# A change to a kernel

A Trainium2 kernel in Tile for eight cores. Each change is traced through the code before it is run; then its result is given, and at the end why.

## The inputs

From the reference program:

~~~python
kernel_name = 'mk_vit_tower_cls_d1_tok_img512_r4_693f46'
~~~

The reference program's inputs, by name, type and shape, before any split over the cores:

~~~text
x: bfloat16 [128, 64, 64, 128]
cls_tok: bfloat16 [1, 1, 128]
L0_tok_conv_w: bfloat16 [3, 3, 1, 128]
L0_tok_conv_b: bfloat16 [128]
L0_attn_W_proj: bfloat16 [128, 128, 4]
L0_attn_W_filt: bfloat16 [128, 128, 3]
L0_ffn_Wg: bfloat16 [128, 8]
L0_ffn_W1: bfloat16 [8, 128, 512]
L0_ffn_b1: bfloat16 [8, 512]
L0_ffn_W2: bfloat16 [8, 512, 128]
L0_ffn_b2: bfloat16 [8, 128]
L0_ffn_ln_g: bfloat16 [128]
L0_ffn_ln_b: bfloat16 [128]
L0_ffn_out_g: bfloat16 [128]
L0_ffn_out_b: bfloat16 [128]
~~~

## The kernel

This version passes the check below.

~~~python
import contextlib
import numpy as np
import concourse.bass as bass
from concourse import mybir
from concourse.libnrt import PhysicalAddress, logical_to_physical_core_id, get_dma_mask_from_physical
BF = mybir.dt.bfloat16
F32 = mybir.dt.float32
U32 = mybir.dt.uint32
ALU = mybir.AluOpType
ACTF = mybir.ActivationFunctionType
EPS = 1e-5
NPAIR = 8
BATCHES = [(0, 1), (2, 3), (4, 5), (6,), (7,)]
XPAIRS = 4
NCTX = 3
NFFN = 6
SHIFT = 0.25
def input_shard_spec():
    return {"x": (("core_a", "core_b", "hbm"), None, None, None)}
def _bf16(a):
    import ml_dtypes
    return np.ascontiguousarray(np.asarray(a, np.float64).astype(np.float32).astype(ml_dtypes.bfloat16))
def _constants():
    R = np.zeros((2, 64, 3, 2, 8))
    for i in range(2):
        for dy in range(3):
            for oy in range(8):
                lo, hi = 8 * oy - 1 + dy, 8 * oy + 6 + dy
                R[i, max(lo, 0):min(hi, 63) + 1, dy, i, oy] = 1.0 / 64
    R = R.reshape(128, 48)
    t = np.arange(64)[:, None]
    w = np.pi * (2 * np.arange(64)[None, :] + 1) / 128
    C, S = np.cos(t * w), np.sin(t * w)
    def blk(m):
        z = np.zeros((128, 128))
        z[:64, :64] = m
        z[64:, 64:] = m
        return z
    fwd = np.stack([blk(C - S), blk(C), blk(-S)], 1)
    inv = np.stack([blk((C - S).T), blk(-S.T), blk(-C.T)], 1) / 64
    half = 64
    tt = np.arange(65)[:, None]
    fr = 10000.0 ** (-np.arange(half) / half)
    phi = tt * fr[None, :]
    pe = np.concatenate([np.sin(phi), np.cos(phi)], 1)
    Gr, Gi = C.T @ pe[:64], -S.T @ pe[:64]
    dup = lambda g: np.concatenate([g, g], 0).T
    G = np.stack([dup(Gr), dup(Gi - Gr), dup(Gr + Gi),
                  np.concatenate([pe[1:], pe[1:]], 0).T,
                  np.repeat(pe[:1], 128, 0).T], 1)
    ident = np.eye(128)[:, None, :]
    cb = np.concatenate([R.reshape(128, 1, 48).reshape(128, 48), ident.reshape(128, 128),
                         fwd.reshape(128, 384), inv.reshape(128, 384)], 1)
    return _bf16(cb), np.ascontiguousarray(G.reshape(128, 640).astype(np.float32))
class Sched:
    CROSS, SAME = 0.2, 0.12
    def __init__(self):
        self.t = dict(PE=0.0, ACT=0.0, DVE=0.0, POOL=0.0, SP=0.0)
        self.written, self.read = {}, {}
        self.streams = []
        self.n = 0
    @staticmethod
    def names(aps):
        return [a if isinstance(a, str) else a.name for a in aps]
    def lag(self, ev, eng):
        t, e = ev
        if e != eng:
            return t + self.CROSS
        return t + (0.0 if e in ("PE", "SP") else self.SAME)
    def earliest(self, op):
        eng = op.eng
        s = self.t[eng]
        for n in op.ins:
            if n in self.written:
                s = max(s, self.lag(self.written[n], eng))
        for n in op.outs:
            if n in self.written:
                s = max(s, self.lag(self.written[n], eng))
            if n in self.read:
                s = max(s, self.lag(self.read[n], eng))
        return s
    def commit(self, op):
        s = self.earliest(op)
        e = s + op.dur
        print('PRED', op.eng, '%.3f %.3f' % (s, op.dur), op.outs[0] if op.outs else '-')
        self.t[op.eng] = e
        for n in op.ins:
            if e > self.read.get(n, (0, ""))[0]:
                self.read[n] = (e, op.eng)
        for n in op.outs:
            self.written[n] = (e, op.eng)
        op.fn()
    def add(self, gen, prio):
        self.streams.append([gen, prio, None, False])
    def step(self, s, value=None):
        try:
            s[2] = s[0].send(value)
        except StopIteration:
            s[2] = None
            self.streams.remove(s)
    def issue(self, s):
        for op in s[2]:
            self.commit(op)
        self.step(s)
    def run(self):
        for s in list(self.streams):
            self.step(s)
        while self.streams:
            moved = True
            while moved:
                moved = False
                for s in list(self.streams):
                    r = s[2]
                    if isinstance(r, Queue) and r.items:
                        self.step(s, r.items.pop(0))
                        moved = True
            best = None
            for s in self.streams:
                r = s[2]
                if isinstance(r, Queue):
                    continue
                if isinstance(r, Alloc):
                    if not r.pool.free:
                        continue
                    est = self.t[r.eng]
                    for n in r.ins:
                        if n in self.written:
                            est = max(est, self.lag(self.written[n], r.eng))
                    f = min(r.pool.free, key=self.free_at)
                    est = max(est, self.free_at(f) + self.CROSS)
                else:
                    est = self.earliest(r[0])
                key = (round(est, 3), s[1])
                if best is None or key < best[0]:
                    best = (key, s)
            assert best is not None, [(type(s[2]).__name__, s[1]) for s in self.streams]
            s = best[1]
            r = s[2]
            if isinstance(r, Alloc):
                f = min(r.pool.free, key=self.free_at)
                r.pool.free.remove(f)
                self.step(s, f)
                assert isinstance(s[2], list)
            self.issue(s)
    def free_at(self, tile):
        n = tile[:].name
        return max(self.read.get(n, (0, ""))[0], self.written.get(n, (0, ""))[0])
class Queue:
    def __init__(self, items=()):
        self.items = list(items)
    def put(self, v):
        self.items.append(v)
class Pool:
    def __init__(self, tiles):
        self.free = list(tiles)
    def put(self, t):
        self.free.append(t)
class Alloc:
    def __init__(self, pool, eng, *ins):
        self.pool, self.eng, self.ins = pool, eng, Sched.names(ins)
class Op:
    def __init__(self, eng, dur, outs, ins, fn):
        self.eng, self.dur, self.fn = eng, dur, fn
        self.outs, self.ins = Sched.names(outs), Sched.names(ins)
def kernel(tc, ins, outs):
    nc = tc.nc
    out = outs[0]
    x = ins["x"]
    cb_np, G_np = _constants()
    cb_d = nc.inline_tensor(cb_np, name="const_bf")
    G_d = nc.inline_tensor(G_np, name="const_g")
    PE, ACT, DVE, POOL, SP = nc.tensor, nc.scalar, nc.vector, nc.gpsimd, nc.sync
    sched = Sched()
    def size(ap):
        n = 1
        for d in ap.shape[1:]:
            n *= d
        return n
    def mm(o, lhsT, rhs, start=True, stop=True, f32=False):
        return Op("PE", max(25, size(rhs) / 1.9 * (4 if f32 else 1)) / 1000, [o], [lhsT, rhs],
                  lambda: PE.matmul(o, lhsT=lhsT, rhs=rhs, start=start, stop=stop))
    def transpose(o, i, ident):
        return Op("PE", 0.07, [o], [i], lambda: PE.transpose(o, i, ident))
    def copy(o, i):
        return [Op("ACT", (51 + 0.833 * size(o)) / 1000, [o], [i], lambda: ACT.copy(out=o, in_=i))]
    def act(o, i, func, **kw):
        return [Op("ACT", (51 + 0.833 * size(o)) / 1000, [o], [i], lambda: ACT.activation(out=o, in_=i, func=func, **kw))]
    def aps(*a):
        return [v for v in a if v is not None and not isinstance(v, (int, float))]
    def dve(name, o, dur=None, reads=(), **kw):
        n = size(o)
        ptr = any(k.startswith("scalar") and v is not None and not isinstance(v, (int, float)) for k, v in kw.items())
        rd = [v for k, v in kw.items() if k in ("in0", "in1", "in_", "in_max", "in_values", "scalar", "scalar1", "scalar2")]
        return [Op("DVE", (65 + 60 * ptr + 1.04 * n) / 1000 if dur is None else dur, [o], aps(*rd), lambda: getattr(DVE, name)(out=o, **kw))]
    def pool(name, o, dur, **kw):
        rd = [v for k, v in kw.items() if k in ("in0", "in1", "in_", "scalar1", "scalar2")]
        return [Op("POOL", dur, [o], aps(*rd), lambda: getattr(POOL, name)(out=o, **kw))]
    with contextlib.ExitStack() as es:
        cpool = es.enter_context(tc.tile_pool(name="const", bufs=1))
        ppool = es.enter_context(tc.tile_pool(name="psum", bufs=1, space=bass.MemoryType.PSUM))
        counter = [0]
        def T(shape, dtype, name):
            return cpool.tile(shape, dtype, name=name)
        def make(n, shape, dtype, name, where=cpool):
            return Pool([where.tile(shape, dtype, name=f"{name}{i}") for i in range(n)])
        ps_s = make(2, [128, 512], F32, "pss", ppool)
        ps_m = make(2, [128, 512], F32, "psm", ppool)
        ps_h = make(2, [128, 512], F32, "psh", ppool)
        ps_o = make(2, [128, 512], F32, "pso", ppool)
        xt = [T([128, 16, 128], BF, f"x{i}") for i in range(4 * XPAIRS)]
        dma = [1.1]
        def moved(tile, nbytes):
            n = tile[:].name
            dma[0] = max(dma[0], sched.read.get(n, (0, ""))[0] + 1.5) + nbytes / 330e3
            sched.written[n] = (dma[0] + 1.6, "SP")
        def load_quarter(p, q):
            t = xt[4 * (p % XPAIRS) + q]
            SP.dma_start(out=t[:], in_=x[2 * p:2 * p + 2, :, 16 * q:16 * q + 16, :].rearrange("i y x c -> (i y) x c"))
            moved(t, 128 * 4096)
        cb = T([128, 944], BF, "cb")
        ACT.dma_start(out=cb[:], in_=cb_d[:, :])
        moved(cb, 128 * 1888)
        for q in range(4):
            load_quarter(0, q)
        Rm = cb[:, 0:48]
        ident = cb[:, 48:176]
        fwd = [cb[:, 176 + 128 * k:176 + 128 * (k + 1)] for k in range(3)]
        inv = [cb[:, 560 + 128 * k:560 + 128 * (k + 1)] for k in range(3)]
        rows = T([11, 128], BF, "rows")
        ACT.dma_start(out=rows[0:9, :], in_=ins["L0_tok_conv_w"].rearrange("a b o c -> (a b o) c"))
        ACT.dma_start(out=rows[9:10, :], in_=ins["L0_ffn_ln_g"].rearrange("(o c) -> o c", o=1))
        ACT.dma_start(out=rows[10:11, :], in_=ins["L0_ffn_ln_b"].rearrange("(o c) -> o c", o=1))
        convb = T([1, 128], BF, "convb")
        ACT.dma_start(out=convb[:], in_=ins["L0_tok_conv_b"].rearrange("(o c) -> o c", o=1))
        ACT.preload_act_table(ACTF.Gelu_apprx_tanh)
        mhalf = T([128, 4], F32, "mhalf")
        POOL.memset(mhalf[:], -0.5)
        S_pool = make(NCTX, [128, 15, 16, 8], BF, "S")
        for st in S_pool.free:
            POOL.memset(st[:, 9:15], 0.0)
        b1r = T([1, 8, 512], BF, "b1r")
        POOL.dma_start(out=b1r[:], in_=ins["L0_ffn_b1"].rearrange("(o e) h -> o e h", o=1))
        Wg = T([128, 8], BF, "Wg")
        POOL.dma_start(out=Wg[:], in_=ins["L0_ffn_Wg"][:, :])
        b2 = T([8, 128], BF, "b2")
        POOL.dma_start(out=b2[:], in_=ins["L0_ffn_b2"][:, :])
        og = T([128, 128], BF, "og")
        POOL.dma_start(out=og[:], in_=ins["L0_ffn_out_g"][:].partition_broadcast(128))
        ob = T([128, 128], BF, "ob")
        POOL.dma_start(out=ob[:], in_=ins["L0_ffn_out_b"][:].partition_broadcast(128))
        iota = T([128, 8], F32, "iota")
        POOL.iota(iota[:], pattern=[[1, 8]], base=0, channel_multiplier=0, allow_small_or_imprecise_dtypes=True)
        sched.t["POOL"] = 7.0
        sched.t["ACT"] = 4.0
        Wf = T([128, 384], BF, "Wf")
        SP.dma_start(out=Wf[:], in_=ins["L0_attn_W_filt"].rearrange("w v s -> w (v s)"))
        moved(Wf, 2 ** 17)
        Wp = T([128, 512], BF, "Wp")
        SP.dma_start(out=Wp[:], in_=ins["L0_attn_W_proj"].rearrange("w v s -> w (v s)"))
        moved(Wp, 2 ** 17)
        clsb = T([128, 128], BF, "clsb")
        SP.dma_start(out=clsb[:], in_=ins["cls_tok"][0, 0, :].partition_broadcast(128))
        moved(clsb, 2 ** 16)
        G = T([128, 5, 128], F32, "G")
        SP.dma_start(out=G[:], in_=G_d[:, :].rearrange("p (f k) -> p f k", f=5))
        moved(G, 128 * 2560)
        W1 = [T([128, 4, 512], BF, f"W1_{g}") for g in range(2)]
        W2 = [T([128, 4, 4, 128], BF, f"W2_{g}") for g in range(2)]
        for g in range(2):
            e0, e1 = 4 * g, 4 * g + 4
            SP.dma_start(out=W1[g][:], in_=ins["L0_ffn_W1"][e0:e1].rearrange("e c h -> c e h"))
            moved(W1[g], 2 ** 19)
        for q in range(4):
            load_quarter(1, q)
        for g in range(2):
            e0, e1 = 4 * g, 4 * g + 4
            SP.dma_start(out=W2[g][:].rearrange("p e k d -> p e (k d)"),
                         in_=ins["L0_ffn_W2"][e0:e1].rearrange("e (p k) d -> p e (k d)", k=4))
            moved(W2[g], 2 ** 19)
        for p in range(2, XPAIRS):
            for q in range(4):
                load_quarter(p, q)
        ones = T([1, 128], BF, "ones")
        DVE.memset(ones[:], 1.0)
        ones_s = T([1, 128], BF, "ones_s")
        DVE.memset(ones_s[:], 1.0 / (128 * SHIFT))
        bgm = T([128, 128], F32, "bgm")
        DVE.memset(bgm[:], 1.0 / 128)
        sched.t["DVE"] = 1.0
        for n, t in ((rows, 4.0), (convb, 5.0), (b1r, 9.0), (Wg, 9.0), (b2, 9.0), (og, 9.0), (ob, 9.0)):
            sched.written[n[:].name] = (t, "SP")
        cols = T([128, 11], F32, "cols")
        lng, lnb = cols[:, 9:10], cols[:, 10:11]
        wk15 = T([128, 5, 3], F32, "wk15")
        diag = [T([128, 9, 128], BF, "diag0"), T([128, 6, 128], BF, "diag1")]
        diag_g = T([128, 128], BF, "diag_g")
        identf = T([128, 128], F32, "identf")
        Ff = T([128, 3, 3, 128], F32, "Ff")
        Ft = T([128, 2, 3, 128], F32, "Ft")
        Wgh = T([128, 2, 8], BF, "Wgh")
        bg = T([128, 1], F32, "bg")
        bgb = T([128, 128], BF, "bgb")
        W1f = [T([128, 512], BF, f"W1f{e}") for e in range(8)]
        Wf32 = T([128, 3, 128], F32, "Wf32")
        Wg32 = T([128, 8], F32, "Wg32")
        Wgf = T([128, 8], F32, "Wgf")
        def dg(k):
            return diag[0][:, k, :] if k < 9 else diag[1][:, k - 9, :]
        def setup_conv():
            tp = yield Alloc(ps_m, "PE", rows[:], cb[:])
            yield [mm(tp[:, 0:11], rows[:, :], ident[0:11, 0:11])]
            yield dve("tensor_copy", cols[:], in_=tp[:, 0:11])
            ps_m.put(tp)
            cw = cols[:, 0:9].rearrange("p (a b) -> p a b", b=3)
            yield dve("tensor_tensor", wk15[:, 1, :], in0=cw[:, :, 0], in1=cw[:, :, 1], op=ALU.add)
            yield dve("tensor_tensor", wk15[:, 2, :], in0=cw[:, :, 1], in1=cw[:, :, 2], op=ALU.add)
            yield dve("tensor_tensor", wk15[:, 0, :], in0=wk15[:, 1, :], in1=cw[:, :, 2], op=ALU.add)
            yield dve("tensor_copy", wk15[:, 3, :], in_=cw[:, :, 0])
            yield dve("tensor_copy", wk15[:, 4, :], in_=cw[:, :, 2])
            for k in range(15):
                yield dve("tensor_scalar", dg(k), dur=0.16, in0=ident, scalar1=wk15[:, k // 3, k % 3:k % 3 + 1], scalar2=None, op0=ALU.mult)
            yield dve("tensor_scalar", diag_g[:], dur=0.16, in0=ident, scalar1=lng, scalar2=None, op0=ALU.mult)
            yield dve("scalar_tensor_tensor", bg[:], in0=lnb, scalar=1.0 / SHIFT, in1=lng, op0=ALU.mult, op1=ALU.subtract)
            yield dve("tensor_scalar", bgm[:], in0=bgm[:], scalar1=bg[:], scalar2=None, op0=ALU.mult)
            yield dve("tensor_copy", bgb[:], in_=bgm[:])
            yield dve("tensor_copy", identf[:], in_=ident)
        def setup_filters():
            yield dve("tensor_copy", Wf32[:], in_=Wf[:].rearrange("w (v s) -> w s v", s=3))
            for f in (4, 3, 0, 1, 2):
                fp = yield Alloc(ps_m, "PE", G[:], Wf32[:])
                yield [mm(fp[:, 0:384], G[:, f, :], Wf32[:].rearrange("p s v -> p (s v)"), f32=True)]
                src = fp[:, 0:384].rearrange("p (s v) -> p s v", s=3)
                yield copy(Ff[:, :, f, :] if f < 3 else Ft[:, f - 3, :, :], src)
                ps_m.put(fp)
        def fold_w1():
            for e in range(8):
                up = yield Alloc(ps_m, "PE", W1[e // 4][:], b1r[:], bgb[:])
                group = [mm(up[:], bgb[:], W1[e // 4][:, e % 4, :], True, False),
                         mm(up[:], ones_s[:], b1r[:, e, :], False, e % 2 == 0)]
                if e % 2:
                    group.append(mm(up[:], diag_g[:], W1[e // 4][:, e % 4, :], False, True))
                yield group
                dst = W1f[e][:].rearrange("c (k p) -> c k p", k=4)
                src = up[:].rearrange("c (p k) -> c k p", k=4)
                if e % 2:
                    yield copy(dst, src)
                else:
                    yield dve("scalar_tensor_tensor", dst, in0=W1[e // 4][:, e % 4, :].rearrange("c (p k) -> c k p", k=4),
                              scalar=lng, in1=src, op0=ALU.mult, op1=ALU.add)
                ps_m.put(up)
                if e == 0:
                    yield dve("tensor_copy", Wg32[:], in_=Wg[:])
                    gp = yield Alloc(ps_m, "PE", bgm[:], Wg32[:])
                    yield [mm(gp[:, 0:8], bgm[:], Wg32[:], f32=True)]
                    yield dve("scalar_tensor_tensor", Wgf[:], in0=Wg32[:], scalar=lng, in1=gp[:, 0:8], op0=ALU.mult, op1=ALU.add)
                    ps_m.put(gp)
                    yield dve("tensor_copy", Wgh[:, 0, :], in_=Wgf[:])
                    yield dve("tensor_tensor", Wgh[:, 1, :], in0=Wgf[:], in1=Wgh[:, 0, :], op=ALU.subtract)
        fin = [T([128, 128], BF, f"fin{p}") for p in range(NPAIR)]
        recv = T([128, NPAIR, 8, 128], BF, "recv")
        Ccls = [T([128, 128], BF, f"Ccls{i}") for i in range(3)]
        class Ctx:
            pass
        def front_ctx(i):
            c = Ctx()
            for n, sh, dt in (("h", [128, 128], F32), ("st", [128, 6], F32), ("mv", [128, 2], F32), ("ve", [128, 1], F32),
                              ("r", [128, 1], F32), ("x1", [128, 128], BF), ("x1T", [128, 128], BF), ("xs", [128, 4, 128], BF),
                              ("kf", [128, 3, 128], BF), ("yt", [128, 128], BF), ("yl", [128, 128], F32)):
                setattr(c, n, T(sh, dt, f"{n}_f{i}"))
            return c
        def ffn_ctx(i):
            c = Ctx()
            for n, sh, dt in (("h2", [128, 128], F32), ("st", [128, 6], F32), ("mv", [128, 2], F32), ("ve", [128, 2], F32),
                              ("r", [128, 2], F32), ("xh", [128, 128], BF), ("xl", [128, 128], F32), ("xnT", [128, 128], BF),
                              ("top", [128, 8], F32), ("idx", [128, 8], U32), ("d", [128, 2], F32), ("th", [128, 2], F32),
                              ("eq", [128, 2, 8], F32), ("g12", [128, 2], F32), ("ga", [128, 2, 8], F32), ("gt", [128, 8], F32),
                              ("gT", [8, 128], BF), ("acc", [128, 128], F32), ("hb", [128, 128], F32), ("u", [128, 128], F32)):
                setattr(c, n, T(sh, dt, f"{n}_b{i}"))
            c.begun = Queue()
            return c
        def stats(c, src):
            yield dve("bn_stats", c.st[:], dur=0.2, in_=src)
            yield dve("bn_aggr", c.mv[:], in_=c.st[:])
        def rsqrt(c):
            yield dve("tensor_scalar", c.ve[:, 0:1], in0=c.mv[:, 1:2], scalar1=EPS, scalar2=None, op0=ALU.add)
            yield pool("tensor_tensor", c.r[:, 0:1], 0.5, in0=c.ve[:, 0:1], in1=mhalf[:, 0:1], op=ALU.pow)
        def project(c):
            yield from stats(c, c.h[:])
            yield from rsqrt(c)
            yield dve("tensor_scalar", c.x1[:], in0=c.h[:], scalar1=c.mv[:, 0:1], scalar2=c.r[:], op0=ALU.subtract, op1=ALU.mult)
            tp = yield Alloc(ps_m, "PE", c.x1[:])
            tb = tp[:].bitcast(BF)[:, 0:128]
            yield [transpose(tb, c.x1[:], ident)]
            yield copy(c.x1T[:], tb)
            ps_m.put(tp)
            pp = yield Alloc(ps_m, "PE", c.x1T[:])
            yield [mm(pp[:], c.x1T[:], Wp[:])]
            yield copy(c.xs[:], pp[:].rearrange("p (v s) -> p s v", s=4))
            ps_m.put(pp)
        def ffn_front(c):
            yield from stats(c, c.h2[:])
            yield dve("tensor_scalar", c.ve[:, 0:1], in0=c.mv[:, 1:2], scalar1=EPS, scalar2=None, op0=ALU.add)
            yield dve("tensor_scalar", c.ve[:, 1:2], in0=c.mv[:, 1:2], scalar1=1.0 + EPS, scalar2=EPS * EPS, op0=ALU.mult, op1=ALU.add)
            yield pool("tensor_tensor", c.r[:], 0.66, in0=c.ve[:], in1=mhalf[:, 0:2], op=ALU.pow)
            yield dve("tensor_scalar", c.xh[:], in0=c.h2[:], scalar1=c.mv[:, 0:1], scalar2=c.r[:, 1:2], op0=ALU.subtract, op1=ALU.mult)
            tp = yield Alloc(ps_m, "PE", c.xh[:])
            tb = tp[:].bitcast(BF)[:, 0:128]
            yield [transpose(tb, c.xh[:], ident)]
            yield act(c.xnT[:], tb, ACTF.Copy, bias=SHIFT)
            ps_m.put(tp)
            yield pool("tensor_scalar", c.xl[:], 0.76, in0=c.h2[:], scalar1=c.mv[:, 0:1], scalar2=c.r[:, 0:1], op0=ALU.subtract, op1=ALU.mult)
        def gates_of(c):
            lp = yield Alloc(ps_m, "PE", c.xnT[:], Wgh[:])
            yield [mm(lp[:, 0:8], c.xnT[:], Wgh[:, 0, :], True, False), mm(lp[:, 0:8], c.xnT[:], Wgh[:, 1, :], False, True)]
            yield dve("max", c.top[:], in_=lp[:, 0:8])
            yield dve("max_index", c.idx[:], in_max=c.top[:], in_values=lp[:, 0:8])
            ps_m.put(lp)
            yield dve("tensor_tensor", c.d[:, 0:1], in0=c.top[:, 0:1], in1=c.top[:, 1:2], op=ALU.subtract)
            yield dve("tensor_tensor", c.d[:, 1:2], in0=c.top[:, 1:2], in1=c.top[:, 0:1], op=ALU.subtract)
            yield act(c.th[:], c.d[:], ACTF.Tanh, scale=0.5)
            sh = [128, 2, 8]
            yield dve("tensor_tensor", c.eq[:], in0=c.idx[:, 0:2].unsqueeze(2).broadcast_to(sh), in1=iota[:].unsqueeze(1).broadcast_to(sh), op=ALU.is_equal)
            yield dve("tensor_scalar", c.g12[:], in0=c.th[:], scalar1=0.5, scalar2=0.5, op0=ALU.mult, op1=ALU.add)
            yield dve("tensor_tensor", c.ga[:], in0=c.eq[:], in1=c.g12[:].unsqueeze(2).broadcast_to(sh), op=ALU.mult)
            yield dve("tensor_tensor", c.gt[:], in0=c.ga[:, 0, :], in1=c.ga[:, 1, :], op=ALU.add)
            tp = yield Alloc(ps_m, "PE", c.gt[:], identf[:])
            yield [transpose(tp[0:8, 0:128], c.gt[:], identf[:])]
            yield copy(c.gT[:], tp[0:8, 0:128])
            ps_m.put(tp)
            bp = yield Alloc(ps_m, "PE", c.gT[:])
            yield [mm(bp[:, 0:128], c.gT[:], b2[:])]
            yield dve("tensor_tensor", c.acc[:], in0=bp[:, 0:128], in1=c.xl[:], op=ALU.add)
            ps_m.put(bp)
        def finish(c, dst):
            yield pool("tensor_tensor", c.hb[:], 0.38, in0=c.h2[:], in1=ob[:], op=ALU.add)
            yield from stats(c, c.acc[:])
            yield from rsqrt(c)
            yield dve("scalar_tensor_tensor", c.u[:], in0=c.acc[:], scalar=c.mv[:, 0:1], in1=og[:], op0=ALU.subtract, op1=ALU.mult)
            yield dve("scalar_tensor_tensor", dst, in0=c.u[:], scalar=c.r[:, 0:1], in1=c.hb[:], op0=ALU.mult, op1=ALU.add)
        q_sp, q_S, q_ffn, q_done, q_load = Queue(), Queue(), Queue(), Queue(), Queue()
        q_exp, q_hps, q_hT, q_o, q_fin = Queue(), Queue(), Queue(), Queue(), Queue()
        f_free, b_free = Queue([front_ctx(i) for i in range(NCTX)]), Queue([ffn_ctx(i) for i in range(NFFN)])
        hT_pool = make(4, [128, 4, 128], BF, "hT")
        def pooling():
            for p in range(NPAIR):
                for q in range(4):
                    t = xt[4 * (p % XPAIRS) + q]
                    sp = yield Alloc(ps_s, "PE", t[:], cb[:])
                    sv = sp[:, 0:288].rearrange("p (o s k) -> p o s k", o=2, s=9)
                    group = []
                    for o in range(2):
                        for xi in range(8):
                            seg = 1 if xi == 0 else (2 if xi == 7 else 0)
                            group.append(mm(sv[:, o, 3 * seg:3 * seg + 3, :].rearrange("p a b -> p (a b)"), t[:, 8 * o + xi, :], Rm,
                                            xi in (0, 1, 7), xi in (0, 6, 7)))
                    yield group
                    q_sp.put(sp)
                    if p + XPAIRS < NPAIR:
                        load_quarter(p + XPAIRS, q)
        def evacuate():
            for p in range(NPAIR):
                S = None
                for q in range(4):
                    sp = yield q_sp
                    sv = sp[:, 0:288].rearrange("p (o s k) -> p s o k", o=2, s=9)
                    if q == 0:
                        S = yield Alloc(S_pool, "ACT", sp[:])
                    yield copy(S[:, 0:9, :, 2 * q:2 * q + 2].rearrange("p s k o -> p s o k"), sv)
                    ps_s.put(sp)
                q_S.put((p, S))
        def front():
            while True:
                c = yield f_free
                item = yield q_S
                if item is None:
                    q_S.put(None)
                    return
                p, S = item
                yield pool("tensor_copy", S[:, 9:12, :, 1:8], 0.4, in_=S[:, 6:9, :, 0:7])
                yield pool("tensor_copy", S[:, 12:15, :, 0:7], 0.4, in_=S[:, 3:6, :, 1:8])
                hp = yield Alloc(ps_m, "PE", S[:], diag[0][:], diag[1][:], convb[:])
                yield [mm(hp[:, 0:128], ones[:], convb[:], True, False)] + [
                    mm(hp[:, 0:128], S[:, k, :, :].rearrange("p a b -> p (a b)"), dg(k), False, k == 14) for k in range(15)]
                S_pool.put(S)
                yield copy(c.h[:], hp[:, 0:128])
                ps_m.put(hp)
                yield from project(c)
                y = c.xs[:, 0, :]
                b = yield b_free
                for i in range(3):
                    yf = yield Alloc(ps_m, "PE", y)
                    yield [mm(yf[:, 128 * f:128 * (f + 1)], fwd[f], y) for f in range(3)]
                    yield dve("tensor_tensor", c.kf[:], in0=yf[:, 0:384].rearrange("p (f v) -> p f v", f=3), in1=Ff[:, i, :, :], op=ALU.mult)
                    ps_m.put(yf)
                    zp = yield Alloc(ps_m, "PE", c.kf[:], Ccls[i][:])
                    yield [mm(zp[:, 0:128], ident, Ccls[i][:], True, False)] + [
                        mm(zp[:, 0:128], inv[f], c.kf[:, f, :], False, f == 2) for f in range(3)]
                    if i < 2:
                        yield dve("tensor_tensor", c.yt[:], in0=zp[:, 0:128], in1=c.xs[:, i + 1, :], op=ALU.mult)
                        y = c.yt[:]
                    else:
                        yield dve("tensor_tensor", c.yl[:], in0=zp[:, 0:128], in1=c.xs[:, 3, :], op=ALU.mult)
                    ps_m.put(zp)
                yield dve("tensor_tensor", b.h2[:], in0=c.yl[:], in1=c.h[:], op=ALU.add)
                f_free.put(c)
                yield from ffn_front(b)
                q_exp.put((p, b))
                yield from gates_of(b)
                b.begun.put(p)
                if p == NPAIR - 1:
                    q_S.put(None)
        def expert_up():
            for _ in range(NPAIR):
                p, b = yield q_exp
                for e in range(8):
                    hps = yield Alloc(ps_h, "PE", b.xnT[:], W1f[e][:])
                    yield [mm(hps[:, 128 * k:128 * (k + 1)], W1f[e][:, 128 * k:128 * (k + 1)], b.xnT[:]) for k in range(4)]
                    q_hps.put((p, b, e, hps))
        def expert_act():
            for _ in range(8 * NPAIR):
                p, b, e, hps = yield q_hps
                hT = yield Alloc(hT_pool, "ACT", hps[:])
                yield act(hT[:].rearrange("p k t -> p (k t)"), hps[:], ACTF.Gelu_apprx_tanh)
                ps_h.put(hps)
                q_hT.put((p, b, e, hT))
        def expert_down():
            for _ in range(8 * NPAIR):
                p, b, e, hT = yield q_hT
                o = yield Alloc(ps_o, "PE", hT[:], W2[e // 4][:])
                yield [mm(o[:, 0:128], hT[:, k, :], W2[e // 4][:, e % 4, k, :], k == 0, k == 3) for k in range(4)]
                hT_pool.put(hT)
                q_o.put((p, b, e, o))
        def expert_sum():
            for _ in range(8 * NPAIR):
                p, b, e, o = yield q_o
                if e == 0:
                    yield b.begun
                yield dve("scalar_tensor_tensor", b.acc[:], in0=o[:, 0:128], scalar=b.gt[:, e:e + 1], in1=b.acc[:], op0=ALU.mult, op1=ALU.add)
                ps_o.put(o)
                if e == 7:
                    q_fin.put((p, b))
        def finishing():
            for _ in range(NPAIR):
                p, b = yield q_fin
                yield from finish(b, fin[p][:])
                b_free.put(b)
                q_done.put(p)
        fin_cls = T([128, 128], BF, "fin_cls")
        cf, cbk = front_ctx("c"), ffn_ctx("c")
        zc = T([128, 128], F32, "zc")
        ycn = T([128, 128], F32, "ycn")
        hTc = T([128, 8, 4], F32, "hTc")
        hgc = T([128, 8, 4], BF, "hgc")
        ocol = T([128, 1], F32, "ocol")
        q_cls = Queue()
        def cls_front():
            yield dve("tensor_copy", cf.h[:], in_=clsb[:])
            yield from project(cf)
            yc = cf.xs[:, 0, :]
            for i in range(3):
                yield dve("tensor_tensor", Ccls[i][:], in0=Ft[:, 0, i, :], in1=yc, op=ALU.mult)
                yield dve("tensor_tensor", zc[:], in0=Ft[:, 1, i, :], in1=yc, op=ALU.mult)
                yield dve("tensor_tensor", ycn[:], in0=zc[:], in1=cf.xs[:, i + 1, :], op=ALU.mult)
                yc = ycn[:]
            yield dve("tensor_tensor", cbk.h2[:], in0=cf.h[:], in1=yc, op=ALU.add)
            q_cls.put(1)
        def cls_ffn():
            yield q_cls
            c = cbk
            yield from ffn_front(c)
            yield from gates_of(c)
            hps = yield Alloc(ps_h, "PE", *[w[:] for w in W1f])
            yield [mm(hps[:, 4 * e + k:4 * e + k + 1], W1f[e][:, 128 * k:128 * (k + 1)], c.xnT[:, 0:1]) for e in range(8) for k in range(4)]
            yield act(hTc[:].rearrange("p e k -> p (e k)"), hps[:, 0:32], ACTF.Gelu_apprx_tanh)
            ps_h.put(hps)
            yield dve("tensor_tensor", hgc[:], in0=hTc[:], in1=c.gt[:].unsqueeze(2).broadcast_to([128, 8, 4]), op=ALU.mult)
            op = yield Alloc(ps_o, "PE", hgc[:], W2[0][:], W2[1][:])
            hgf = hgc[:].rearrange("p e k -> p (e k)")
            yield [mm(op[:, 0:1], W2[ek // 16][:, ek // 4 % 4, ek % 4, :], hgf[:, ek:ek + 1], ek == 0, ek == 31) for ek in range(32)]
            yield copy(ocol[:], op[:, 0:1])
            ps_o.put(op)
            op = yield Alloc(ps_o, "PE", ocol[:])
            yield [mm(op[:, 0:128], ocol[:].broadcast_to([128, 128]), identf[:], f32=True)]
            yield dve("tensor_tensor", c.acc[:], in0=op[:, 0:128], in1=c.acc[:], op=ALU.add)
            ps_o.put(op)
            yield from finish(c, fin_cls[:])
            q_cls.put(2)
        nb = len(BATCHES)
        v_in = out[:, 1:65, :].rearrange("(r m) t c -> m t r c", r=8)
        POOLE, SPE = mybir.EngineType.Pool, mybir.EngineType.SP
        order = tc.manual_schedule(engines={mybir.EngineType.PE, mybir.EngineType.Activation, mybir.EngineType.DVE, POOLE})
        with order, tc.collective(replica_groups=[list(range(8))], shared_outs=[recv[:]], sems=nb) as cc:
            def exchange(b, stores):
                pairs = BATCHES[b]
                for arm in tc.SwitchCoreId([POOLE, SPE], n=128):
                    r = arm.logical % 8
                    root = logical_to_physical_core_id(arm.logical - r, arm.node_id_4)
                    pa = PhysicalAddress.from_phys(root, node_id=arm.node_id_4)
                    if r:
                        mask = get_dma_mask_from_physical(arm.pa.phys, root)
                        for p in pairs:
                            cc.remote_dma(recv[:, p, r, :], fin[p][:], remote_sem=cc.sems[b],
                                          pid=pa.pnc, routing_id=pa.rid, dma_engine_mask=mask)
                        continue
                    if b == 0:
                        cc.wait_entry_barrier(synchronizes=[recv[:]])
                    if b == 2:
                        SP.dma_start(out=out[:, 0, :], in_=fin_cls[:])
                    for p in pairs:
                        SP.dma_start(out=out[2 * p:2 * p + 2, 1:65, :], in_=fin[p][:])
                    for sb in stores:
                        total = 0
                        for s in range(1, 8):
                            src = logical_to_physical_core_id(arm.logical + s, arm.node_id_4)
                            total += bin(get_dma_mask_from_physical(src, root)).count("1") * len(BATCHES[sb])
                        cc.wait_inc(cc.sems[sb], total, acquire=[recv[:]])
                        for p in BATCHES[sb]:
                            for i in range(2):
                                SP.dma_start(out=v_in[2 * p + i, :, 1:8, :], in_=recv[64 * i:64 * (i + 1), p, 1:8, :])
            def sending():
                for b, pairs in enumerate(BATCHES):
                    for _ in pairs:
                        yield q_done
                    if b == 2:
                        yield q_cls
                    stores = ([b - 1] if b else []) + ([b] if b == nb - 1 else [])
                    yield [Op("POOL", 1.0, [], [fin[p][:] for p in pairs], lambda: exchange(b, stores))]
            sched.add(setup_conv(), 0)
            sched.add(setup_filters(), 4)
            sched.add(cls_front(), 3)
            sched.add(fold_w1(), 5)
            for i in range(NCTX):
                sched.add(front(), 2)
            sched.add(pooling(), 6)
            sched.add(evacuate(), 1)
            sched.add(expert_sum(), 0)
            sched.add(expert_act(), 0)
            sched.add(expert_down(), 7)
            sched.add(expert_up(), 8)
            sched.add(finishing(), 0)
            sched.add(sending(), 1)
            sched.add(cls_ffn(), 5)
            sched.run()
            print("PREDICTED", sched.t)
~~~

## The check

Each version is built for the chip and then run in the instruction-level simulator with its race detector on. The run must end, and the outputs must be finite and agree with the reference within bounds. A version can fail by a data race, a semaphore race, a deadlock, NaN or inf, wrong values, a read of memory that it has not written, or a refusal by the build. The simulator fills memory that was never written with NaN and refuses most reads of bytes that still belong to an earlier tile. Tile gives a tile its slot at its first write; tiles of one tag take their slots in the order in which the code first writes them, while other ready work may be reordered; a deadlock over slots is found when the kernel is built.

## Change 1, to the kernel above

~~~diff
--- before.py
+++ after.py
@@ -13,7 +13,7 @@
 BATCHES = [(0, 1), (2, 3), (4, 5), (6,), (7,)]
 XPAIRS = 4
 NCTX = 3
-NFFN = 6
+NFFN = 8
 SHIFT = 0.25
 def input_shard_spec():
     return {"x": (("core_a", "core_b", "hbm"), None, None, None)}
@@ -57,6 +57,7 @@
     def __init__(self):
         self.t = dict(PE=0.0, ACT=0.0, DVE=0.0, POOL=0.0, SP=0.0)
         self.written, self.read = {}, {}
+        self.held = set()
         self.streams = []
         self.n = 0
     @staticmethod
@@ -71,8 +72,7 @@
         eng = op.eng
         s = self.t[eng]
         for n in op.ins:
-            if n in self.written:
-                s = max(s, self.lag(self.written[n], eng))
+            s = max(s, self.lag(self.written[n], eng) if n in self.written and n not in self.held else 1e9)
         for n in op.outs:
             if n in self.written:
                 s = max(s, self.lag(self.written[n], eng))
@@ -91,7 +91,7 @@
             self.written[n] = (e, op.eng)
         op.fn()
     def add(self, gen, prio):
-        self.streams.append([gen, prio, None, False])
+        self.streams.append([gen, prio if isinstance(prio, list) else [prio], None])
     def step(self, s, value=None):
         try:
             s[2] = s[0].send(value)
@@ -124,16 +124,17 @@
                         continue
                     est = self.t[r.eng]
                     for n in r.ins:
-                        if n in self.written:
-                            est = max(est, self.lag(self.written[n], r.eng))
+                        est = max(est, self.lag(self.written[n], r.eng) if n in self.written and n not in self.held else 1e9)
                     f = min(r.pool.free, key=self.free_at)
                     est = max(est, self.free_at(f) + self.CROSS)
                 else:
                     est = self.earliest(r[0])
-                key = (round(est, 3), s[1])
+                if est > 1e8:
+                    continue
+                key = (round(est, 3), s[1][0])
                 if best is None or key < best[0]:
                     best = (key, s)
-            assert best is not None, [(type(s[2]).__name__, s[1]) for s in self.streams]
+            assert best is not None, [(type(s[2]).__name__, s[1][0]) for s in self.streams]
             s = best[1]
             r = s[2]
             if isinstance(r, Alloc):
@@ -218,20 +219,21 @@
             SP.dma_start(out=t[:], in_=x[2 * p:2 * p + 2, :, 16 * q:16 * q + 16, :].rearrange("i y x c -> (i y) x c"))
             moved(t, 128 * 4096)
         cb = T([128, 944], BF, "cb")
+        rows = T([9, 128], BF, "rows")
+        rows2 = T([2, 128], BF, "rows2")
+        convb = T([1, 128], BF, "convb")
+        ACT.dma_start(out=rows[:], in_=ins["L0_tok_conv_w"].rearrange("a b o c -> (a b o) c"))
         ACT.dma_start(out=cb[:], in_=cb_d[:, :])
         moved(cb, 128 * 1888)
+        ACT.dma_start(out=convb[:], in_=ins["L0_tok_conv_b"].rearrange("(o c) -> o c", o=1))
+        ACT.dma_start(out=rows2[0:1, :], in_=ins["L0_ffn_ln_g"].rearrange("(o c) -> o c", o=1))
+        ACT.dma_start(out=rows2[1:2, :], in_=ins["L0_ffn_ln_b"].rearrange("(o c) -> o c", o=1))
         for q in range(4):
             load_quarter(0, q)
         Rm = cb[:, 0:48]
         ident = cb[:, 48:176]
         fwd = [cb[:, 176 + 128 * k:176 + 128 * (k + 1)] for k in range(3)]
         inv = [cb[:, 560 + 128 * k:560 + 128 * (k + 1)] for k in range(3)]
-        rows = T([11, 128], BF, "rows")
-        ACT.dma_start(out=rows[0:9, :], in_=ins["L0_tok_conv_w"].rearrange("a b o c -> (a b o) c"))
-        ACT.dma_start(out=rows[9:10, :], in_=ins["L0_ffn_ln_g"].rearrange("(o c) -> o c", o=1))
-        ACT.dma_start(out=rows[10:11, :], in_=ins["L0_ffn_ln_b"].rearrange("(o c) -> o c", o=1))
-        convb = T([1, 128], BF, "convb")
-        ACT.dma_start(out=convb[:], in_=ins["L0_tok_conv_b"].rearrange("(o c) -> o c", o=1))
         ACT.preload_act_table(ACTF.Gelu_apprx_tanh)
         mhalf = T([128, 4], F32, "mhalf")
         POOL.memset(mhalf[:], -0.5)
@@ -287,10 +289,11 @@
         bgm = T([128, 128], F32, "bgm")
         DVE.memset(bgm[:], 1.0 / 128)
         sched.t["DVE"] = 1.0
-        for n, t in ((rows, 4.0), (convb, 5.0), (b1r, 9.0), (Wg, 9.0), (b2, 9.0), (og, 9.0), (ob, 9.0)):
+        for n, t in ((rows, 3.0), (convb, 7.0), (rows2, 9.0), (mhalf, 2.0), (iota, 7.0), (ones, 1.0), (ones_s, 1.0), (bgm, 1.0), (b1r, 9.0), (Wg, 9.0), (b2, 9.0), (og, 9.0), (ob, 9.0)):
             sched.written[n[:].name] = (t, "SP")
-        cols = T([128, 11], F32, "cols")
-        lng, lnb = cols[:, 9:10], cols[:, 10:11]
+        cols = T([128, 9], F32, "cols")
+        cols2 = T([128, 2], F32, "cols2")
+        lng, lnb = cols2[:, 0:1], cols2[:, 1:2]
         wk15 = T([128, 5, 3], F32, "wk15")
         diag = [T([128, 9, 128], BF, "diag0"), T([128, 6, 128], BF, "diag1")]
         diag_g = T([128, 128], BF, "diag_g")
@@ -304,12 +307,14 @@
         Wf32 = T([128, 3, 128], F32, "Wf32")
         Wg32 = T([128, 8], F32, "Wg32")
         Wgf = T([128, 8], F32, "Wgf")
+        held = [diag[0][:].name, diag[1][:].name, Ff[:].name, Ft[:].name, Wgh[:].name]
+        sched.held.update(held)
         def dg(k):
             return diag[0][:, k, :] if k < 9 else diag[1][:, k - 9, :]
         def setup_conv():
             tp = yield Alloc(ps_m, "PE", rows[:], cb[:])
-            yield [mm(tp[:, 0:11], rows[:, :], ident[0:11, 0:11])]
-            yield dve("tensor_copy", cols[:], in_=tp[:, 0:11])
+            yield [mm(tp[:, 0:9], rows[:, :], ident[0:9, 0:9])]
+            yield dve("tensor_copy", cols[:], in_=tp[:, 0:9])
             ps_m.put(tp)
             cw = cols[:, 0:9].rearrange("p (a b) -> p a b", b=3)
             yield dve("tensor_tensor", wk15[:, 1, :], in0=cw[:, :, 0], in1=cw[:, :, 1], op=ALU.add)
@@ -319,6 +324,11 @@
             yield dve("tensor_copy", wk15[:, 4, :], in_=cw[:, :, 2])
             for k in range(15):
                 yield dve("tensor_scalar", dg(k), dur=0.16, in0=ident, scalar1=wk15[:, k // 3, k % 3:k % 3 + 1], scalar2=None, op0=ALU.mult)
+            sched.held -= set(held[0:2])
+            tp = yield Alloc(ps_m, "PE", rows2[:], cb[:])
+            yield [mm(tp[:, 0:2], rows2[:, :], ident[0:2, 0:2])]
+            yield dve("tensor_copy", cols2[:], in_=tp[:, 0:2])
+            ps_m.put(tp)
             yield dve("tensor_scalar", diag_g[:], dur=0.16, in0=ident, scalar1=lng, scalar2=None, op0=ALU.mult)
             yield dve("scalar_tensor_tensor", bg[:], in0=lnb, scalar=1.0 / SHIFT, in1=lng, op0=ALU.mult, op1=ALU.subtract)
             yield dve("tensor_scalar", bgm[:], in0=bgm[:], scalar1=bg[:], scalar2=None, op0=ALU.mult)
@@ -332,6 +342,9 @@
                 src = fp[:, 0:384].rearrange("p (s v) -> p s v", s=3)
                 yield copy(Ff[:, :, f, :] if f < 3 else Ft[:, f - 3, :, :], src)
                 ps_m.put(fp)
+                if f == 3:
+                    sched.held.discard(held[3])
+            sched.held.discard(held[2])
         def fold_w1():
             for e in range(8):
                 up = yield Alloc(ps_m, "PE", W1[e // 4][:], b1r[:], bgb[:])
@@ -355,7 +368,9 @@
                     yield dve("scalar_tensor_tensor", Wgf[:], in0=Wg32[:], scalar=lng, in1=gp[:, 0:8], op0=ALU.mult, op1=ALU.add)
                     ps_m.put(gp)
                     yield dve("tensor_copy", Wgh[:, 0, :], in_=Wgf[:])
+                    sched.held.discard(held[4])
                     yield dve("tensor_tensor", Wgh[:, 1, :], in0=Wgf[:], in1=Wgh[:, 0, :], op=ALU.subtract)
+                    sched.held.discard(held[4])
         fin = [T([128, 128], BF, f"fin{p}") for p in range(NPAIR)]
         recv = T([128, NPAIR, 8, 128], BF, "recv")
         Ccls = [T([128, 128], BF, f"Ccls{i}") for i in range(3)]
@@ -374,7 +389,7 @@
                               ("r", [128, 2], F32), ("xh", [128, 128], BF), ("xl", [128, 128], F32), ("xnT", [128, 128], BF),
                               ("top", [128, 8], F32), ("idx", [128, 8], U32), ("d", [128, 2], F32), ("th", [128, 2], F32),
                               ("eq", [128, 2, 8], F32), ("g12", [128, 2], F32), ("ga", [128, 2, 8], F32), ("gt", [128, 8], F32),
-                              ("gT", [8, 128], BF), ("acc", [128, 128], F32), ("hb", [128, 128], F32), ("u", [128, 128], F32)):
+                              ("gT", [8, 128], BF), ("acc", [128, 128], F32)):
                 setattr(c, n, T(sh, dt, f"{n}_b{i}"))
             c.begun = Queue()
             return c
@@ -432,11 +447,11 @@
             yield dve("tensor_tensor", c.acc[:], in0=bp[:, 0:128], in1=c.xl[:], op=ALU.add)
             ps_m.put(bp)
         def finish(c, dst):
-            yield pool("tensor_tensor", c.hb[:], 0.38, in0=c.h2[:], in1=ob[:], op=ALU.add)
+            yield pool("tensor_tensor", c.h2[:], 0.38, in0=c.h2[:], in1=ob[:], op=ALU.add)
             yield from stats(c, c.acc[:])
             yield from rsqrt(c)
-            yield dve("scalar_tensor_tensor", c.u[:], in0=c.acc[:], scalar=c.mv[:, 0:1], in1=og[:], op0=ALU.subtract, op1=ALU.mult)
-            yield dve("scalar_tensor_tensor", dst, in0=c.u[:], scalar=c.r[:, 0:1], in1=c.hb[:], op0=ALU.mult, op1=ALU.add)
+            yield dve("scalar_tensor_tensor", c.acc[:], in0=c.acc[:], scalar=c.mv[:, 0:1], in1=og[:], op0=ALU.subtract, op1=ALU.mult)
+            yield dve("scalar_tensor_tensor", dst, in0=c.acc[:], scalar=c.r[:, 0:1], in1=c.h2[:], op0=ALU.mult, op1=ALU.add)
         q_sp, q_S, q_ffn, q_done, q_load = Queue(), Queue(), Queue(), Queue(), Queue()
         q_exp, q_hps, q_hT, q_o, q_fin = Queue(), Queue(), Queue(), Queue(), Queue()
         f_free, b_free = Queue([front_ctx(i) for i in range(NCTX)]), Queue([ffn_ctx(i) for i in range(NFFN)])
@@ -468,7 +483,7 @@
                     yield copy(S[:, 0:9, :, 2 * q:2 * q + 2].rearrange("p s k o -> p s o k"), sv)
                     ps_s.put(sp)
                 q_S.put((p, S))
-        def front():
+        def front(prio):
             while True:
                 c = yield f_free
                 item = yield q_S
@@ -476,6 +491,7 @@
                     q_S.put(None)
                     return
                 p, S = item
+                prio[0] = 1 + p / 10
                 yield pool("tensor_copy", S[:, 9:12, :, 1:8], 0.4, in_=S[:, 6:9, :, 0:7])
                 yield pool("tensor_copy", S[:, 12:15, :, 0:7], 0.4, in_=S[:, 3:6, :, 1:8])
                 hp = yield Alloc(ps_m, "PE", S[:], diag[0][:], diag[1][:], convb[:])
@@ -630,15 +646,16 @@
             sched.add(cls_front(), 3)
             sched.add(fold_w1(), 5)
             for i in range(NCTX):
-                sched.add(front(), 2)
-            sched.add(pooling(), 6)
-            sched.add(evacuate(), 1)
-            sched.add(expert_sum(), 0)
-            sched.add(expert_act(), 0)
+                prio = [1]
+                sched.add(front(prio), prio)
+            sched.add(pooling(), 2)
+            sched.add(evacuate(), 0)
+            sched.add(expert_act(), 5)
+            sched.add(expert_sum(), 6)
             sched.add(expert_down(), 7)
             sched.add(expert_up(), 8)
-            sched.add(finishing(), 0)
-            sched.add(sending(), 1)
-            sched.add(cls_ffn(), 5)
+            sched.add(finishing(), 5)
+            sched.add(sending(), 0)
+            sched.add(cls_ffn(), 4)
             sched.run()
             print("PREDICTED", sched.t)
~~~

### Trace

1. The diff, hunk by hunk.
- `NFFN = 8`: two more FFN contexts.
- `Sched.held`: a host-side set of names. `earliest` and the `Alloc` estimate return 1e9 for an input that is unwritten or held, and such streams are skipped.
- `add` wraps the priority in a list.
- `rows` shrinks to `[9,128]`; new `rows2 [2,128]`; DMAs on ACT are reordered.
- The initial `sched.written` list grows.
- `cols [128,9]`, new `cols2 [128,2]`; `lng`, `lnb` move to `cols2`.
- `held` names diag0, diag1, Ff, Ft, Wgh; discards are placed in the setup streams.
- `hb` and `u` disappear; `finish` works in place on `c.h2` and `c.acc`.
- `front(prio)` and new stream priorities.

2. Who writes the new tiles? `rows[:]` is filled by the nine conv rows (`a b o` = 9). `rows2[0:1]` takes the gain and `rows2[1:2]` the bias. The first matmul uses K=9 with `ident[0:9, 0:9]` into `tp[:, 0:9]`, the second K=2 with `ident[0:2, 0:2]` into `tp[:, 0:2]`. `tensor_copy` then fills all of `cols` and `cols2`. Both operands start at partition 0 and the outputs fit one bank, within the limit the Trainium skill's PSUM page sets for a matmul output. Column 0 of `cols2` is the gain and column 1 the bias, as `lng`, `lnb` name them. Values agree.

3. Can an op now be permanently at 1e9? Names read in the streams:
- cb, xt, Wf, Wp, clsb, G, W1, W2 are recorded by `moved`.
- rows, convb, rows2, mhalf, iota, ones, ones_s, bgm, b1r, Wg, b2, og, ob are in the list.
- identf, diag_g, bgb, W1f and Ccls are written by committed ops.

A bitcast result `tb` is written and read through the same object. No input lacks a writer.

4. `issue` commits a whole group, while only `r[0]` or the Alloc inputs are tested. Could a later member carry 1e9 into `self.t`? In `fold_w1` the third matmul reads `diag_g`, which setup_conv writes before `bgb`, and `bgb` is an Alloc input. The `zp` group lists `Ccls[i]` and `kf`; `inv` is cb. The `hp` group lists both diag tiles. The `ocol` matmul reads `identf`, which gates_of has already needed. The `hps` group of the class token lists all W1f. Every group is covered.

5. Does a stream block on its own held name? `Wgh[:, 1, :]` is computed with `in1=Wgh[:, 0, :]`. While Wgh stays held that op would be 1e9 for ever. The first `sched.held.discard(held[4])` stands between the two writes, so it proceeds; the second discard changes nothing. The diag, Ff and Ft tiles are only outputs inside their setup streams.

6. That early discard opens another question: can `gates_of` be committed between the two Wgh writes and read an unwritten half? After the copy the second op is estimated at copy end plus 0.12, a PE reader at no less than copy end plus 0.2, so a reader wins only if another DVE op slips in and a gate is ready just then.
 Rough clocks follow. cb ends at 2.23, four x quarters at 8.59, then Wf 9.0, Wp 9.4, clsb 9.6, G 10.6, W1_0 12.2, so W1_0 is usable near 13.8. bgb is ready near 10.5. The e=0 group, its 0.65 DVE op, Wg32, the small matmul and Wgf put Wgh near 16.
 The class token has clsb near 11.2, project until about 14, nine chained DVE operations at about 0.3 each until about 17, then `ffn_front` until about 19.5. Pair 0 has its last quarter at 10.2, convolution until about 13, project until about 15.5, three filter rounds until about 19, so its gates come after 20.
 A margin of some 3 µs remains; these are estimates, not an exact schedule.

7. Are the other discards placed after the last write? Code after a `yield` resumes after the commit. The diag release follows all 15 `dg(k)` ops. Filters run f = 4, 3, 0, 1, 2, so Ft is released after f == 3, with both slices in place, and Ff after f == 2. Readers of these three families therefore follow every write in trace order, and Tile supplies the waits.

8. Can holding Ff jam the two ps_m tiles? A front takes `yf` and then waits with it for Ff, while setup_filters needs a ps_m tile. Two fronts doing this at once would starve it. Pair 1 quarters are queued after W1_1 (13.8), so they arrive from about 16.9 to 21.7, and that front reaches `yf` well after 24. Filters start near 12 and each takes about 0.8 on PE plus 0.37 on ACT, so Ff is complete near 17. Only pair 0 can hold one tile meanwhile; the other serves the filters. Ccls waits hold no tile, since `yf` is put back before `zp` is allocated. cls_front waits for Ft without a tile.

9. `finish` in place: `c.h2` is rewritten by POOL after expert_sum has passed `e == 7`, which required `b.begun`, put after gates_of. All readers of the old h2 (stats, xh, xl) are earlier in the trace. `c.acc` is overwritten after bn_stats read it; the last op reads new acc and new h2. The formula is unchanged, element by element at equal addresses, so nothing is read after being replaced.

10. Sending: `q_done` counts completions, not pair numbers. If pair 3 finished before pair 2, the exchange Op lists `fin[p]` for its batch and the new rule holds it until they are written. Semaphore totals in `exchange` are untouched. cls_ffn already sits on `q_cls` before the first put, while sending reaches it only after six completions, so the tokens go to their owners.

11. Space: seven contexts each lose 1024 B and two more contexts of about 2.6 KB arrive, a net decrease. rows2 and cols2 add a few hundred bytes.

12. Weighing: no certain fault is found. The riskiest new access is the read of `Wgh[:, 1, :]` after the early discard; the 0.12 against 0.2 lag, and gates ready microseconds after Wgh, close it in the likely schedule. The second risk is the yf/Ff tile hold, closed by the late arrival of pair 1. The forecast is a pass, with some doubt over the hand-estimated schedule.

Verdict before the run: it passes the check (chance of passing: 83 in 100).

### Result

The version passed the check.

## Why change 1 passed

A near version read memory that it had not written, or went out of bounds:

~~~text
concourse.bass_interp.WorkerFailure: Worker process crashed during simulation: 1 (exit code 1), 2 (exit code 1), 3 (exit code 1), 4 (exit code 1), 5 (exit code 1), 6 (exit code 1), 7 (exit code 1), 8 (exit code 1)
Worker 1 raised RuntimeError: Attempt to read data for sbuf tensor Wgh_201 (id: 56) accessed memory that's uninitialized
(The other workers' errors are in this exception's `raised`, and on stderr.)
~~~

From that version to this one (the hunks that bear on the fault; 2 others are left out):

~~~diff
--- before.py
+++ after.py
@@ -58,4 +58,5 @@
         self.t = dict(PE=0.0, ACT=0.0, DVE=0.0, POOL=0.0, SP=0.0)
         self.written, self.read = {}, {}
+        self.held = set()
         self.streams = []
         self.n = 0
@@ -72,6 +73,5 @@
         s = self.t[eng]
         for n in op.ins:
-            if n in self.written:
-                s = max(s, self.lag(self.written[n], eng))
+            s = max(s, self.lag(self.written[n], eng) if n in self.written and n not in self.held else 1e9)
         for n in op.outs:
             if n in self.written:
@@ -125,10 +125,11 @@
                     est = self.t[r.eng]
                     for n in r.ins:
-                        if n in self.written:
-                            est = max(est, self.lag(self.written[n], r.eng))
+                        est = max(est, self.lag(self.written[n], r.eng) if n in self.written and n not in self.held else 1e9)
                     f = min(r.pool.free, key=self.free_at)
                     est = max(est, self.free_at(f) + self.CROSS)
                 else:
                     est = self.earliest(r[0])
+                if est > 1e8:
+                    continue
                 key = (round(est, 3), s[1][0])
                 if best is None or key < best[0]:
@@ -289,5 +290,5 @@
         DVE.memset(bgm[:], 1.0 / 128)
         sched.t["DVE"] = 1.0
-        for n, t in ((rows, 3.0), (convb, 7.0), (rows2, 9.0), (b1r, 9.0), (Wg, 9.0), (b2, 9.0), (og, 9.0), (ob, 9.0)):
+        for n, t in ((rows, 3.0), (convb, 7.0), (rows2, 9.0), (mhalf, 2.0), (iota, 7.0), (ones, 1.0), (ones_s, 1.0), (bgm, 1.0), (b1r, 9.0), (Wg, 9.0), (b2, 9.0), (og, 9.0), (ob, 9.0)):
             sched.written[n[:].name] = (t, "SP")
         cols = T([128, 9], F32, "cols")
@@ -307,4 +308,6 @@
         Wg32 = T([128, 8], F32, "Wg32")
         Wgf = T([128, 8], F32, "Wgf")
+        held = [diag[0][:].name, diag[1][:].name, Ff[:].name, Ft[:].name, Wgh[:].name]
+        sched.held.update(held)
         def dg(k):
             return diag[0][:, k, :] if k < 9 else diag[1][:, k - 9, :]
@@ -362,5 +369,7 @@
                     ps_m.put(gp)
                     yield dve("tensor_copy", Wgh[:, 0, :], in_=Wgf[:])
+                    sched.held.discard(held[4])
                     yield dve("tensor_tensor", Wgh[:, 1, :], in0=Wgf[:], in1=Wgh[:, 0, :], op=ALU.subtract)
+                    sched.held.discard(held[4])
         fin = [T([128, 128], BF, f"fin{p}") for p in range(NPAIR)]
         recv = T([128, NPAIR, 8, 128], BF, "recv")
~~~

The place most likely to break was Python-side issue order. `Sched.run` commits whichever stream has the lowest estimate, and each commit calls `op.fn()`, so a reader committed before its writer comes earlier in the program, where no dependency on the later write can protect it. That rule comes from the code.

The near version tested only `if n in self.written`, so a name with no write yet cost nothing and a partly written tile looked ready. Its message is "Attempt to read data for sbuf tensor Wgh_201 ... accessed memory that's uninitialized". The reader is in the pair of matmuls in `gates_of`, `Wgh[:, 0, :]` and `Wgh[:, 1, :]`: the only other read of the tile, `in1=Wgh[:, 0, :]`, follows its own write in the same stream. The message names neither the instruction nor the half.

Here an unwritten or held input costs 1e9, and `if est > 1e8: continue` skips the stream. `sched.held.update(held)` covers Wgh until `Wgh[:, 0, :]` is committed. Between the two halves only the estimates protect: the second DVE write can start 0.12 after the copy, or later if another DVE op is committed first, and a PE reader no sooner than 0.2. That gap is not a guard by construction, but it held in this run. diag0, diag1 and Ft are released after their last writes, and Ff after the loop.

On a chip. No chip run of this version is shown, and a pass in the simulator leaves that open.

The trace in hindsight. Step 6 asked the right question: Wgh is released between its halves, and lag lets the second write go first. Its clocks do not stand. In the near version nothing held back a reader of an unwritten Wgh, and a reader was committed ahead of a write. That speaks against the "margin of some 3 µs" in step 6 and against "gates ready microseconds after Wgh" in step 12: the hold, not a margin, keeps the reader behind the first write, and the lag must then order the second. Step 8 also rests on hand-estimated clocks; the pass shows only that the order held and that no tile jam occurred in this schedule.

Step 11 holds. Six old ffn contexts plus `cbk` lose `hb` and `u`, 2 × 512 B each. Without them a context holds h2, xl and acc at 512 B, xh, xnT and gT at 256 B, and about 300 B of small tiles, near 2.6 KB; two add about 5.2 KB against 7 KB lost.

To carry over. When a hand-written scheduler chooses program order, check that every reader's estimate is blocked until the last partial write of its tile is committed, and check any release placed between two partial writes separately.
